# A change to a kernel

A Trainium2 kernel in raw Bass. Each change is traced through the code before it is run; then its result is given, and at the end why.

## The inputs

From the reference program:

~~~python
kernel_name = 'mk_adaln_d2_jaxref_r4_5ddfe7'
~~~

The reference program's inputs, by name, type and shape:

~~~text
L0_attn_x: float32 [16, 512, 256]
L0_attn_Wk: float32 [256, 256]
L0_attn_Wq: float32 [256, 256]
L0_attn_Wv: float32 [256, 256]
L0_attn_Wu: float32 [256, 256]
L0_attn_kln_w: float32 [16]
L0_attn_kln_b: float32 [16]
L0_attn_qln_w: float32 [16]
L0_attn_qln_b: float32 [16]
L0_ffn_w1_w: float32 [1024, 256]
L0_ffn_w1_s: float32 [1024]
L0_ffn_w2_w: float32 [1024, 256]
L0_ffn_w2_s: float32 [1024]
L0_ffn_h1_w: float32 [1024, 1024]
L0_ffn_h1_s: float32 [1024]
L0_ffn_h2_w: float32 [1024, 1024]
L0_ffn_h2_s: float32 [1024]
L0_ffn_w3_w: float32 [256, 1024]
L0_ffn_w3_s: float32 [256]
L0_c: float32 [16, 256]
L0_wmod: float32 [256, 1536]
L1_attn_W_in: float32 [256, 1024]
L1_attn_W_xproj: float32 [512, 96]
L1_attn_W_dt: float32 [64, 512]
L1_attn_b_dt: float32 [512]
L1_attn_A_log: float32 [512, 16]
L1_attn_D: float32 [512]
L1_attn_W_out: float32 [512, 256]
L1_ffn_weight: float32 [256, 256]
L1_ffn_bias: float32 [256]
L1_c: float32 [16, 256]
L1_wmod: float32 [256, 1536]
~~~

## The kernel

This version passes the check below. Parts that the changes do not touch are left out, as marked.

~~~python
from contextlib import ExitStack
import numpy as np
import concourse.bass as bass
from concourse import mybir
F32 = mybir.dt.float32
F32R = mybir.dt.float32r
I32 = mybir.dt.int32
ALU = mybir.AluOpType
ACT = mybir.ActivationFunctionType
AX = mybir.AxisListType
P = 128
D = 256
DC = D // P
T = 512
TT = T // P
HEADS = 16
HS = D // HEADS
# ... lines 18 to 22 left out
NS = 16
RANK = 64
FT = HM // 2 + 2 * HM + D // P
BC2 = RANK + 2 * NS
QB = 32
# ... lines 28 to 33 left out
def build(nc, a, y_fm, x2_store=None):
    B = a["x_fm"].shape[0] - 1
    ctx = ExitStack()
    with ctx:
# ... lines 38 to 49 left out
        wqk = sb("wqk", [P, DC, 2 * D])
        wv = sb("wv", [P, DC, D])
        wu = sb("wu", [P, DC, D])
# ... lines 53 to 55 left out
        wout = sb("wout", [P, IM, D])
        wdq = sb("wdq", [P, DC, D])
        bc_sel = sb("bc_sel", [P, 2 * NS], F32R)
# ... lines 59 to 65 left out
        a_neg = sb("a_neg", [P, IM, NS])
# ... lines 67 to 86 left out
        rest_flag = sb("rest_flag", [1, 1], I32)
# ... lines 88 to 104 left out
        REST = 7168
# ... lines 106 to 110 left out
        v_tok = part(REST + 4096, TT, D)
# ... lines 112 to 116 left out
        qk_n = part(REST + 14336, 2, 2 * D)
        rsum4 = part(REST + 15360, TT, P)
        qk_sq = part(REST + 15872, 2 * D)
# ... lines 120 to 122 left out
        PAIR = 2 * D // QB
        q_y, q_p, q_t1, q_t2, = (part(REST + 16384 + 512 * i, PAIR, QB) for i in range(4))
        z_s = part(REST + 16384, IM, T)
        xd_rows = part(REST + 18432, 2, PAIR, QB)
        x_dbl = part(REST + 19456, T)
        xd_t = part(REST + 18432, DC, T)
        sums = sb("sums", [P, TT, HEADS])
        row_min = sb("row_min", [P, TT * HEADS])
        qk_var = sb("qk_var", [P, 2 * HEADS])
        qk_rstd = sb("qk_rstd", [P, 2 * HEADS])
# ... lines 133 to 135 left out
        q_am = sb("q_am", [P, PAIR])
        q_sc = sb("q_sc", [P, PAIR])
# ... lines 138 to 142 left out
        set_pe, set_act, set_dve, set_pool = (sem(f"set_{e}") for e in ("pe", "act", "dve", "pool"))
# ... lines 144 to 172 left out
        tok_done, tok_copied, quantised, back_done, back_copied, ff_done, ff_added, out_ready, rotated = (
            sem(n) for n in ("tok_done", "tok_copied", "quantised", "back_done", "back_copied", "ff_done", "ff_added", "out_ready", "rotated"))
        def bcast_c(v, n=DC):
            return v[:, None, :].to_broadcast([P, n, T])
# ... lines 177 to 185 left out
        def dve_centre(dve, src, k, bk):
            dve.wait_ge(ln_mean, k)
            if k > 1:
                dve.wait_ge(ln_out, DC * (k - 1))
            dve.tensor_tensor(ln_x[:, :, :], src[:, :, :], bcast_c(bank(bk)), ALU.subtract).then_inc(ln_cent, 1)
        def dve_scale(dve, k):
            dve.wait_ge(ln_rstd, k)
            dve.tensor_tensor(ln_x[:, :, :], ln_x[:, :, :], bcast_c(ln_s[:, 1, :]), ALU.mult).then_inc(ln_norm, 1)
        def act_square(act, k):
            act.wait_ge(ln_cent, k)
            if k > 1:
                act.wait_ge(ln_norm, k - 1)
            act.activation(ln_s[:, :, :], ln_x[:, :, :], ACT.Square).then_inc(ln_sq, 1)
        def act_rstd(act, k, bk):
            act.wait_ge(ln_var, k)
            act.activation(ln_s[:, 0, :], bank(bk), ACT.Ln, bias=eps[:, 0:1]).then_inc(ln_log, 1)
            act.wait_ge(ln_log, k)
            act.activation(ln_s[:, 1, :], ln_s[:, 0, :], ACT.Exp, scale=-0.5).then_inc(ln_rstd, 1)
        def act_affine(act, dst, k, m, scale, shift):
            act.wait_ge(ln_norm, k)
            for c in range(DC):
# ... lines 207 to 242 stand in the diff
        wm = [part(REST + 2560 + i * DC * 6 * D, DC, 6 * D) for i in range(2)]
        c_in = part(REST + 128, 2, DC * B)
        a_log = part(REST + 256, IM * NS)
        qk_in = part(REST + 384, 4)
        grp = part(REST + 400, DC * 2 * D // HS)
        ffw = part(REST + 1024, DC * D // QB, QB)
        tmp_g = part(REST + 1536, 2 * 2 * DC * B)
        sel_in = part(REST + 2048, 2 * NS)
        SETUP_LOADS = [(ident, "ident"), (mean_mat, "mean_mat"), (causal, "causal"), (head_mask, "head_mask"),
                       (head_rows, "head_rows"), (wqk, "wqk"), (wv, "wv"), (wu, "wu"),
                       (win, "win"), (wxp, "wxp"), (wdt, "wdt"), (wout, "wout"), (s1, "s1"), (s2, "s2"), (sh1, "sh1"),
                       (sh2, "sh2"), (s3, "s3"), (ffb, "ffb"), (bdt, "bdt"), (d_skip, "d_skip")]
        def whole(t):
            return t[tuple(slice(None) for _ in t.shape)]
        with nc.Block() as block:
            n_set = len(SETUP_LOADS) + 8
            @block.sync
            def _(sp):
# ... lines 261 to 267 left out
                sp.dma_start(ffw.rearrange("p a b -> p (a b)"), a["ffw"]).then_inc(loaded, 16)
# ... lines 269 to 273 left out
            def _(act):
# ... lines 275 to 281 left out
                act.activation(wdq[:, :, :], ps[:, 2:2 + DC, 0:D], ACT.Copy).then_inc(set_act, 1)
                act.activation(bc_sel[:, :], sel_in, ACT.Copy).then_inc(set_act, 1)
            @block.tensor
            def _(pe):
                pe.wait_ge(loaded, 16 * n_set)
                pe.wait_ge(set_act, 1)
                for i in range(2):
                    for m in range(6 * DC):
                        for c in range(DC):
                            mm = pe.matmul(ps[:, i, m * B:(m + 1) * B], wm[i][:, c, m * P:(m + 1) * P],
                                           c_s[:, i, c * B:(c + 1) * B], start=(c == 0), stop=(c == DC - 1))
                    mm.then_inc(set_pe, 1)
                pe.wait_ge(set_dve, QN)
                for r in range(DC):
                    rows = ffw.rearrange("p a b -> p (a b)")
                    for c in range(DC):
                        mm = pe.transpose(ps[:, 2 + c, r * P:(r + 1) * P], rows[:, r * D + c * P:r * D + (c + 1) * P], ident[:, :])
                mm.then_inc(set_pe, 1)
            @block.gpsimd
            def _(pool):
                pool.memset(eps[:, :], LN_EPS).then_inc(set_pool, 1)
            @block.vector
# ... lines 304 to 310 stand in the diff
                dve.wait_ge(set_dve, QN + 1)
                dve.tensor_scalar(grp, grp, 1.0 / HS, None, ALU.mult).then_inc(set_dve, 1)
                dve.wait_ge(set_dve, QN + 2)
                dve.tensor_tensor(w_h, w_h, grp[:, :, None].to_broadcast([P, G, HS]), ALU.subtract).then_inc(set_dve, 1)
                dve.tensor_scalar(qkw[:, 0:2], qk_in[:, 0:2], -1.0 / float(np.sqrt(HS)), None, ALU.mult).then_inc(set_dve, 1)
                dve.tensor_copy(qkw[:, 2:4], qk_in[:, 2:4]).then_inc(set_dve, 1)
                dve.wait_ge(set_act, 2)
                dve.tensor_scalar(a_neg[:, :, :], a_neg[:, :, :], -1.0, None, ALU.mult).then_inc(set_dve, 1)
                n = QN + 6
                for i in range(2):
                    dve.wait_ge(set_act, 3 + i)
                    for at in (CA, CB):
                        v = mod[i][:, at:at + DC, :]
                        dve.tensor_scalar(v, v, 1.0, None, ALU.add).then_inc(set_dve, 1)
                        n += 1
                    for j, at in enumerate((GA, GB)):
                        v = mod[i][:, at:at + DC, :].rearrange("p a b -> p (a b)")
                        t = tmp_g[:, j * DC * B:(j + 1) * DC * B]
                        dve.tensor_scalar(t, v, 0.0, 2.0, ALU.is_ge, ALU.mult).then_inc(set_dve, 1)
                        dve.scalar_tensor_tensor(v, v, -1.0, v, ALU.mult, ALU.max).then_inc(set_dve, 1)
                        n += 2
                        dve.wait_ge(set_dve, n)
                        dve.tensor_scalar(v, v, 0.25, None, ALU.max).then_inc(set_dve, 1)
                        n += 1
                        dve.wait_ge(set_dve, n)
                        dve.scalar_tensor_tensor(v, t, -1.0, v, ALU.add, ALU.mult).then_inc(set_dve, 1)
                        n += 1
                        dve.wait_ge(set_dve, n)
        X, Y, Z = 6, 7, 5
        EARLY, SCAN_Q, SCAN_STEP = 4, 43, 7
# ... lines 341 to 344 left out
        STEPS = TT * (HEADS + 2)
        BACK_N = 2 * P
        def z_pe(pe, half):
            for m in (2 * half, 2 * half + 1):
                if m >= 2:
                    pe.wait_ge(z_ready, m - 1)
                for c in range(DC):
                    mm = pe.matmul(bank(X + m % 2), win[:, c, DI + m * P:DI + (m + 1) * P], h3[:, c, :], start=(c == 0), stop=(c == DC - 1))
                mm.then_inc(z_done, 1)
        def z_act(act, half):
            for m in (2 * half, 2 * half + 1):
                act.wait_ge(z_done, m + 1)
                act.activation(z_s[:, m, :], bank(X + m % 2), ACT.Silu).then_inc(z_ready, 1)
        def z_dve(dve, half):
            for m in (2 * half, 2 * half + 1):
                dve.wait_ge(z_ready, m + 1)
                dve.tensor_tensor(acc[:, m, :], acc[:, m, :], z_s[:, m, :], ALU.mult).then_inc(gated, 1)
        def side_pe(pe, q, fin, pre, k_fin, k_pre):
            if fin and q in (0, 2):
# ... lines 364 to 366 left out
                for k in range(IM):
                    mm = pe.matmul(bank(X + m), wout[:, k, m * P:(m + 1) * P], acc[:, k, :], start=(k == 0), stop=(k == IM - 1))
                mm.then_inc(out_done, 1)
            if pre and q == 1:
                pe_mean(pe, xb, k_pre, Z)
            if pre and q == 5:
                pe_var(pe, k_pre, Z)
            if fin and q == 9:
                pe.wait_ge(out_added, DC)
                pe_mean(pe, xc, k_fin, X)
            if fin and q == 14:
                pe_var(pe, k_fin, Y)
            if pre and q in (12, 14, 16, 18):
# ... lines 380 to 386 left out
            if pre and q == 21:
# ... lines 388 to 391 left out
            if fin and q in (21, 22):
                pe.wait_ge(ln_out, DC * k_fin)
                for t in (2 * (q - 21), 2 * (q - 21) + 1):
                    for c in range(DC):
                        mm = pe.transpose(bank(X + t // 2)[:, (t % 2) * D + c * P:(t % 2) * D + (c + 1) * P], h_ln[:, c, t * P:(t + 1) * P],
                                          ident[:, :])
                mm.then_inc(tok_done, 1)
            if pre and q in (25, 27, 29, 31):
# ... lines 400 to 406 left out
            if pre and q >= SCAN_Q:
                n, at = (q - SCAN_Q) // SCAN_STEP, (q - SCAN_Q) % SCAN_STEP
                if n < EARLY and at in (0, 4):
                    if at == 4:
                        pe.wait_ge(b_ready, IM * (n + 1))
                    elif n == 0:
# ... lines 413 to 415 left out
                    row = n if at == 0 else NS + n
                    pe.matmul(bank(Z), bc_sel[:, row:row + 1].to_broadcast([P, P]), bc_parts[:, :], start=True,
                              stop=True).then_inc(b_spread if at == 0 else c_spread, 1)
            if fin and q in (53, 54):
                pair = q - 53
                pe.wait_ge(quantised, QN * (pair + 1))
                rows = xd_rows[:, pair, :, :].rearrange("p a b -> p (a b)")
                for c in range(DC):
                    for t in range(2):
                        mm = pe.transpose(bank(X + pair)[:, c * BACK_N + t * P:c * BACK_N + (t + 1) * P],
                                          rows[:, t * D + c * P:t * D + (c + 1) * P], ident[:, :])
                mm.then_inc(back_done, 1)
            if fin and q in (59, 60):
                m = q - 59
                pe.wait_ge(back_copied, 2)
                for c in range(DC):
                    mm = pe.matmul(bank(X + m), wdq[:, c, m * P:(m + 1) * P], xd_t[:, c, :], start=(c == 0), stop=(c == DC - 1))
                mm.then_inc(ff_done, 1)
        def side_act(act, q, fin, pre, k_fin, k_pre):
            if pre and q == 3:
                act_square(act, k_pre)
            if pre and q == 7:
                act_rstd(act, k_pre, Z)
            if pre and q == 10:
                act_affine(act, h3, k_pre, m1, CA, SA)
            if fin and q == 12:
                act_square(act, k_fin)
            if fin and q == 16:
                act_rstd(act, k_fin, Y)
            if fin and q == 19:
                act_affine(act, h_ln, k_fin, m2, CB, SB)
            if pre and q in (13, 15, 17, 19):
# ... lines 448 to 450 left out
            if pre and q == 22:
# ... lines 452 to 454 left out
            if fin and q in (23, 24):
                pair = q - 23
                act.wait_ge(tok_done, pair + 1)
                act.activation(xd_rows[:, pair, :, :].rearrange("p a b -> p (a b)"), bank(X + pair), ACT.Copy).then_inc(tok_copied, 1)
            if pre and q == 33:
                act.wait_ge(dt_min, IM)
                act.activation(dt, dt, ACT.Exp).then_inc(dt_exp, 1)
            if pre and q == 35:
                act.wait_ge(dt_exp, 1)
                act.activation(dt, dt, ACT.Ln, bias=1.0).then_inc(dt_log, 1)
            if pre and q >= SCAN_Q:
                n, at = (q - SCAN_Q) // SCAN_STEP, (q - SCAN_Q) % SCAN_STEP
# ... lines 467 to 472 left out
            if fin and q in (56, 57):
                pair = q - 56
                act.wait_ge(back_done, 2)
                act.activation(xd_t[:, :, pair * BACK_N:(pair + 1) * BACK_N], bank(X + pair).rearrange("p (c t) -> p c t", c=DC),
                               ACT.Copy).then_inc(back_copied, 1)
            if fin and q in (63, 64):
# ... lines 479 to 481 left out
        def side_dve(dve, q, fin, pre, k_fin, k_pre):
            if pre and q == 2:
                dve_centre(dve, xb, k_pre, Z)
            if pre and q == 9:
                dve_scale(dve, k_pre)
            if fin and q in (3, 4):
                m = q - 3
                dve.wait_ge(out_done, m + 1)
                dve.scalar_tensor_tensor(xc[:, m, :], bank(X + m), m2[:, GA + m:GA + m + 1], xc[:, m, :], ALU.mult,
                                         ALU.add).then_inc(out_added, 1)
            if fin and q == 11:
                dve_centre(dve, xc, k_fin, X)
            if fin and q == 18:
                dve_scale(dve, k_fin)
            if pre and q == 23:
                dve.wait_ge(xd_copied, 2)
                dve.tensor_tensor(bc_parts[BC2:P, :], bank(Z)[BC2:P, :], bc_parts[BC2:P, :].bitcast(F32), ALU.subtract).then_inc(xd_split, 1)
            if fin and 25 <= q < 25 + 2 * QN:
# ... lines 500 to 506 stand in the diff
                dve.tensor_scalar(dt[:, m, :], bank(Z), bdt[:, m:m + 1], 0.0, ALU.add, ALU.min).then_inc(dt_min, 1)
            if pre and q == 37:
                dve.wait_ge(dt_log, 1)
                dve.tensor_scalar(dt, dt, 0.001, 0.1, ALU.max, ALU.min).then_inc(dt_ready, 1)
            if pre and 38 <= q < 38 + IM:
                m = q - 38
                dve.wait_ge(dt_ready, 1)
                dve.tensor_tensor(u[:, m, :], dt[:, m, :], acc[:, m, :], ALU.mult).then_inc(u_ready, 1)
            if pre and q >= SCAN_Q:
                n, at = (q - SCAN_Q) // SCAN_STEP, (q - SCAN_Q) % SCAN_STEP
                for m in (0, 1) if at % 2 else (2, 3):
                    s = IM * n + m
                    if n >= EARLY:
                        pass
                    elif at in (1, 2):
                        dve.wait_ge(b_spread, n + 1)
                        dve.wait_ge(u_ready, m + 1)
                        if s >= IM:
                            dve.wait_ge(acc_done, s - IM + 1)
                        dve.tensor_tensor(early_h(s), u[:, m, :], bank(Z), ALU.mult).then_inc(b_ready, 1)
                    elif at in (3, 4):
                        dve.wait_ge(a_ready, s + 1)
                        dve.wait_ge(b_ready, s + 1)
                        dve.tensor_tensor_scan(early_h(s), early_a(s), early_h(s), 0.0, ALU.mult, ALU.add).then_inc(scanned, 1)
                    elif at in (5, 6):
                        dve.wait_ge(c_spread, n + 1)
                        dve.wait_ge(scanned, s + 1)
                        dve.tensor_tensor(early_h(s), early_h(s), bank(Z), ALU.mult).then_inc(y_ready, 1)
            if fin and q in (61, 62):
                m = q - 61
# ... lines 537 to 543 stand in the diff
                    pool.tensor_scalar(acc[:, m, :], acc[:, m, :], d_skip[:, m:m + 1], None, ALU.mult).then_inc(acc_init, 1)
            if pre and q >= SCAN_Q:
                n, at = (q - SCAN_Q) // SCAN_STEP, (q - SCAN_Q) % SCAN_STEP
                if n < EARLY and at in (5, 6):
                    for m in (2 * (at - 5), 2 * (at - 5) + 1):
                        s = IM * n + m
                        pool.wait_ge(y_ready, s + 1)
                        if n == 0:
                            pool.wait_ge(acc_init, m + 1)
                        else:
                            pool.wait_ge(acc_done, s - IM + 1)
                        pool.tensor_tensor(acc[:, m, :], acc[:, m, :], early_h(s), ALU.add).then_inc(acc_done, 1)
        def side_sync(sp, b, fin):
            if fin:
                sp.wait_ge(out_ready, DC)
                sp.dma_start(y_fm[b - 2], xc[:, :, :]).then_inc(stored, 16)
                sp.wait_ge(stored, 16)
        stage = part(0, 3, HM * P)
# ... lines 562 to 584 left out
        def split_dve(dve, q):
            t = q // 3
            if t < FT and q % 3 == 1:
# ... lines 588 to 590 left out
                dve.tensor_tensor(wrest[:, t % 2, :], stage[:, t % 3, :], wring[:, t % 3, :].bitcast(F32), ALU.subtract).then_inc(w_split, 1)
            if t < FT and q % 3 == 2:
                dve.wait_ge(w_split, t + 1)
                dve.tensor_reduce(rest_max[:, t:t + 1], wrest[:, t % 2, :].bitcast(F32), AX.X, ALU.max,
                                  apply_absolute_value=True).then_inc(w_measured, 1)
# ... lines 596 to 598 left out
        def find_flag():
            with nc.Block() as block:
                @block.sync
                def _(sp):
                    first_tiles(sp)
                @block.vector
                def _(dve):
                    dve.tensor_reduce(rest_col[:, :], rest_max[:, :], AX.X, ALU.max).then_inc(w_measured, 1)
                    dve.wait_ge(flag_turned, 1)
                    dve.tensor_reduce(rest_one[:, :], bank(0)[0:1, 0:P], AX.X, ALU.max).then_inc(w_measured, 1)
                    dve.wait_ge(w_measured, FT + 2)
                    dve.tensor_scalar(rest_flag[:, :], rest_one[:, :], 0.0, None, ALU.is_gt).then_inc(w_measured, 1)
                    dve.wait_ge(w_measured, FT + 3)
                @block.tensor
                def _(pe):
                    pe.wait_ge(w_measured, FT + 1)
                    pe.transpose(bank(0)[0:1, 0:P], rest_col[:, :], ident[:, :]).then_inc(flag_turned, 1)
            return nc.values_load(rest_flag[0:1, 0:1], engines=(mybir.EngineType.PE, mybir.EngineType.SP), min_val=0, max_val=1)
# ... lines 617 to 622 stand in the diff
                act.activation(q_t[:, :, t * P:(t + 1) * P], src[:, 0:DC, :], ACT.Identity, bias=qkw[:, 1:2], scale=qkw[:, 0:1]).then_inc(qt_ready, 1)
                act.activation(k_t[:, :, t * P:(t + 1) * P], src[:, DC:2 * DC, :], ACT.Identity, bias=qkw[:, 3:4], scale=qkw[:, 2:3]).then_inc(kt_ready, 1)
            def copy_turned(eng, g, j, copy):
                eng.wait_ge(turned, TT * g + j + 1)
                if g >= 2:
                    eng.wait_ge(pv_done, TT * (g - 2) + j + 1)
                n = T - j * P
                copy(probs_t[:, g % 2, KB_AT[j]:KB_AT[j] + n], bank(2 + j % 2)[:, 0:n]).then_inc(evac[j % 2], 1)
            with nc.Block() as block:
                @block.sync
                def _(sp):
                    if first:
                        split_sync(sp)
                    elif att:
                        first_tiles(sp)
                    side_sync(sp, b, fin)
                @block.gpsimd
                def _(pool):
                    if att:
                        pool.memset(v_win.rearrange("p a b c -> p (a b c)"), 0.0).then_inc(vwin_clear, 1)
                        pool.memset(rsum4, 0.0).then_inc(rsum_clear, 1)
                        pool.wait_ge(vwin_clear, 1)
                        pool.wait_ge(v_copied, TT)
                    def head(h):
                        w = h % HC
                        if h >= HC:
                            pool.wait_ge(pv_done, TT * (h - HC + 1))
                        pool.tensor_copy(v_win[:, w, :, w * HS:(w + 1) * HS], v_tok[:, :, h * HS:(h + 1) * HS]).then_inc(v_ready, 1)
                        if h == 0:
                            pool.wait_ge(qt_ready, TT)
                        if h >= 4:
                            pool.wait_ge(scores_done, TT * (h - 3))
                        pool.tensor_scalar(q_mask[:, h % 4, :], q_t[:, h // HC, :], head_mask[:, w:w + 1], None,
                                           ALU.mult).then_inc(q_masked, 1)
                    for h in range(3 if att else 0):
                        head(h)
# ... lines 659 to 665 stand in the diff
                        if fin:
                            for half in range(2):
                                z_pe(pe, half)
                        for q in range(STEPS):
                            side_pe(pe, q, *side)
                        return
                    if fin:
                        z_pe(pe, 0)
                    pe.wait_ge(att_in, DC)
                    for t in range(TT + 1):
                        if t < TT:
                            if t >= 2:
                                pe.wait_ge(qk_normed, t - 1)
                                pe.wait_ge(qk_squared, t - 1)
                                pe.wait_ge(v_copied, t - 1)
                            for c in range(DC):
                                pe.matmul(bank(t % 2), h_ln[:, c, t * P:(t + 1) * P], wqk[:, c, :], start=(c == 0), stop=(c == DC - 1))
                            for c in range(DC):
                                mm = pe.matmul(bank(2 + t % 2)[:, 0:D], h_ln[:, c, t * P:(t + 1) * P], wv[:, c, :],
                                               start=(c == 0), stop=(c == DC - 1))
                            mm.then_inc(qkv_done, 1)
                        if fin and t == 2:
# ... lines 688 to 696 left out
                    for h in range(HEADS + 2):
                        if h < HEADS:
                            pe.wait_ge(q_masked, h + 1)
                        for j in range(TT):
                            if h < HEADS:
# ... lines 702 to 706 left out
                            if 1 <= h <= HEADS:
# ... lines 708 to 712 left out
                                elif g >= 1:
# ... lines 714 to 743 left out
                def _(act):
                    if not att:
                        if fin:
                            for half in range(2):
                                z_act(act, half)
                        for q in range(STEPS):
# ... lines 750 to 758 left out
                    for t in range(TT):
# ... lines 760 to 763 left out
                        act.activation(v_tok[:, t, :], bank(2 + t % 2)[:, 0:D], ACT.Copy).then_inc(v_copied, 1)
                        act.wait_ge(qk_summed, t + 1)
                        if t >= 1:
                            act.wait_ge(qk_normed, t)
                        act.activation(qk_rstd[:, :], qk_var[:, :], ACT.Ln, bias=eps[:, 0:1]).then_inc(qk_logged, 1)
                        act.wait_ge(qk_logged, t + 1)
                        act.activation(qk_rstd[:, :], qk_rstd[:, :], ACT.Exp, scale=-0.5).then_inc(qk_rstd_ready, 1)
                        if t >= 1:
                            qk_columns(act, t - 1)
                        if fin and t in (0, 2):
                            z_act(act, t // 2)
                    qk_columns(act, TT - 1)
                    for h in range(HEADS + 2):
                        for j in range(TT):
                            if h < HEADS:
                                n = TT * h + j
                                if n == TT * (HC + 2):
                                    copy_out(0)
                                act.wait_ge(min_ready, n + 1)
                                if h >= 2 and j == 0:
                                    act.wait_ge(turned, TT * (h - 1))
# ... lines 785 to 791 stand in the diff
                                split_act(act, TT * h + j)
                    copy_out(1)
                    act.wait_ge(rsum_turned, 1)
                    act.activation(rsum_t, bank(0), ACT.Copy).then_inc(rsum_copied, 1)
                @block.vector
                def _(dve):
                    n = 0
                    picks = [(att, m0, 0, b), (pre, m1, 1, b - 1), (fin, m2, 1, b - 2)]
                    for on, dst, layer, at in picks:
                        if on:
                            src = mod[layer][:, :, at:at + 1] if isinstance(at, int) else mod[layer][:, :, bass.ds(at, 1)]
                            dve.tensor_copy(dst[:, :], src.rearrange("p a b -> p (a b)")).then_inc(mod_ready, 1)
                            n += 1
                    dve.wait_ge(mod_ready, n)
                    if att:
                        dve.tensor_tensor(g3[:, :], m0[:, GB:GB + DC], s3[:, :], ALU.mult).then_inc(mod_ready, 1)
                        n += 1
                    if fin:
                        dve.tensor_tensor(gbias[:, :], m2[:, GB:GB + DC], ffb[:, :], ALU.mult).then_inc(mod_ready, 1)
                        n += 1
                    dve.wait_ge(mod_ready, n)
                    if not att:
                        if fin:
                            for half in range(2):
                                z_dve(dve, half)
                        for q in range(STEPS):
                            side_dve(dve, q, *side)
                        return
                    for t in range(TT):
                        dve.wait_ge(qk_squared, t + 1)
                        if t >= 1:
                            dve.wait_ge(qk_logged, t)
                        dve.tensor_reduce(qk_var[:, :], qk_sq.rearrange("p (h s) -> p h s", s=HS), AX.X, ALU.add).then_inc(qk_summed, 1)
                        dve.wait_ge(qk_rstd_ready, t + 1)
                        if t >= 2:
                            dve.wait_ge(qk_turned, t - 1)
                        dve.tensor_tensor(qk_n[:, t % 2, :].rearrange("p (h s) -> p h s", s=HS),
                                          bank(t % 2).rearrange("p (h s) -> p h s", s=HS),
                                          qk_rstd[:, :, None].to_broadcast([P, 2 * HEADS, HS]), ALU.mult).then_inc(qk_normed, 1)
                        if fin and t in (0, 2):
                            z_dve(dve, t // 2)
                    for h in range(HEADS + 2):
                        for j in range(TT):
                            if h < HEADS:
                                n = TT * h + j
                                dve.wait_ge(scores_done, n + 1)
# ... lines 838 to 844 stand in the diff
                                split_dve(dve, TT * h + j)
                        if h == HEADS - 1:
                            dve.wait_ge(exp_done, TT * HEADS)
                            dve.wait_ge(rsum_clear, 1)
                            dve.reciprocal(rsum4[:, :, 0:HEADS], sums[:, :, :]).then_inc(rsum_ready, 1)
                    dve.wait_ge(rsum_spread, 1)
                    for c in range(DC):
                        dve.wait_ge(o_copied, c + 1)
                        dve.tensor_tensor(o_t[:, c, :], o_raw[c], bank(2 + c), ALU.mult).then_inc(o_normed, 1)
                    for m in range(DC):
                        dve.wait_ge(att_out, m + 1)
                        dve.scalar_tensor_tensor(xa[:, m, :], bank(m), m0[:, GA + m:GA + m + 1], xn[:, m, :], ALU.mult,
                                                 ALU.add).then_inc(att_added, 1)
        UNITS = 3 * HM + DC
        def part_b(b, ffn, scan, k_ffn, k_next, has_rest):
            first = EARLY if scan else 0
            def shares(n):
                i, of = n - first, NS - 1 - first
                return range(UNITS * i // of, min(UNITS, UNITS * (i + 1) // of)) if ffn else ()
# ... lines 864 to 868 left out
            with nc.Block() as block:
# ... lines 870 to 887 left out
                def _(pe):
                    def product(bk, r, at, src, K, fresh=None):
                        for k in range(K):
                            if k == K - 1:
                                with pe.If(has_rest > 0):
                                    pe.wait_ge(rest_loaded[r % 2], 16 * (r // 2 + 1))
                                    for i in range(K):
                                        if fresh is not None:
# ... lines 896 to 899 left out
                            if fresh is not None:
# ... lines 901 to 905 left out
                    def unit(n):
                        if n < HM:
                            if n >= 2:
                                pe.wait_ge(gated_up, n - 1)
                            r = n // 2
                            if n % 2 == 0:
                                pe.wait_ge(w_loaded[r % 3], 16 * (r // 3 + 1))
                            for i in range(2):
                                mm = product(4 + 2 * (n % 2) + i, r, ((n % 2) * 2 + i) * DC * P, h_parts, DC)
                            mm.then_inc(up_done, 1)
                        else:
                            m = n - HM
                            r = m + HM // 2
                            if m in (0, 1, 2, 3):
                                pe.wait_ge(gated_up, HM - 1 if m < 2 else HM)
                            if m >= 4:
                                pe.wait_ge(gelu_done, 2 * (m - 3))
                            src = hid_b if HM <= m < 2 * HM else hid_a
                            pe.wait_ge(w_loaded[r % 3], 16 * (r // 3 + 1))
                            mm = product(4 + m % 4, r, 0, src, HM, HM * (m // HM) if m % HM == 0 else None)
                            mm.then_inc(mid_done, 1)
                    def spread(n):
                        for which in range(2):
                            row = which * NS + n
                            mm = pe.matmul(bank(2 * (n % 2) + which), bc_sel[:, row:row + 1].to_broadcast([P, P]), bc_parts[:, :],
                                           start=True, stop=True)
                        mm.then_inc(bc_done, 1)
                    if scan:
                        spread(first)
# ... lines 935 to 939 left out
                    for n in range(first, NS):
                        if scan and n + 1 < NS:
                            if n > first:
                                pe.wait_ge(y_ready, IM * n)
                            spread(n + 1)
                        for j in shares(n):
                            unit(j)
# ... lines 947 to 951 left out
                def _(act):
                    def unit(n):
                        if n < HM:
                            act.wait_ge(up_done, n + 1)
                            if n >= 2:
                                act.wait_ge(gated_up, n - 1)
                            act.activation(gate[:, n % 2, :], bank(4 + 2 * (n % 2)), ACT.Silu, scale=s1[:, n:n + 1]).then_inc(gate_ready, 1)
                            if n >= 1:
                                round_up(n - 1)
                        elif n < 3 * HM:
                            if n == HM:
                                round_up(HM - 1)
                            m = n - HM
                            act.wait_ge(mid_done, m + 1)
                            act.wait_ge(hid_split, n - 3)
                            dst, s = (hid_b, sh1) if m < HM else (hid_a, sh2)
                            for to in (dst[0][:, m % HM, :], full[n % 4]):
                                act.activation(to, bank(4 + m % 4), ACT.Gelu, scale=s[:, m % HM:m % HM + 1]).then_inc(gelu_done, 1)
# ... lines 970 to 972 left out
                    def decay(n):
                        for m in range(IM):
                            s = IM * n + m
                            if s >= IM * first + 6:
# ... lines 977 to 979 left out
                    if scan:
                        decay(first)
# ... lines 982 to 988 left out
                    for n in range(first, NS):
                        if scan and n + 1 < NS:
                            decay(n + 1)
                        for j in shares(n):
                            unit(j)
                        if n == first + 2:
                            act.activation(xc[:, :, :], xb[:, :, :], ACT.Copy).then_inc(rotated, 1)
                    if ffn:
                        act_square(act, k_next)
                        act_rstd(act, k_next, 7)
                        act.wait_ge(ffn_added, DC)
                        act.wait_ge(rotated, 1)
                        act.activation(xb[:, :, :], xa[:, :, :], ACT.Copy).then_inc(rotated, 1)
                @block.vector
                def _(dve):
                    def unit(n):
                        if n < HM:
                            dve.wait_ge(gate_ready, n + 1)
                            if n >= 4:
                                dve.wait_ge(hid_split, n - 3)
                            dve.scalar_tensor_tensor(full[n % 4], bank(5 + 2 * (n % 2)), s2[:, n:n + 1], gate[:, n % 2, :],
                                                     ALU.mult, ALU.mult).then_inc(gated_up, 1)
                        elif n >= 3 * HM:
                            m = n - 3 * HM
# ... lines 1013 to 1019 stand in the diff
                            s = IM * n + m
# ... lines 1021 to 1048 stand in the diff
                        if n >= 3 * HM:
                            return
                        if n < HM:
                            pool.wait_ge(up_rounded, n + 1)
                        else:
                            pool.wait_ge(gelu_done, 2 * (n - HM + 1))
                        to = hid_b if HM <= n < 2 * HM else hid_a
                        pool.tensor_tensor(to[1][:, n % HM, :], full[n % 4], to[0][:, n % HM, :].bitcast(F32), ALU.subtract).then_inc(hid_split, 1)
                    if ffn:
                        for c in range(DC):
                            pool.wait_ge(h_rounded, c + 1)
                            pool.tensor_tensor(h_parts[1][:, c, :], h_ln[:, c, :], h_parts[0][:, c, :].bitcast(F32), ALU.subtract).then_inc(h_split, 1)
                    for n in range(first, NS):
                        if scan:
                            for m in range(IM):
                                s = IM * n + m
                                pool.wait_ge(y_ready, s + 1)
                                if s >= IM:
                                    pool.wait_ge(acc_done, s - IM + 1)
                                pool.tensor_tensor(acc[:, m, :], acc[:, m, :], hb[:, s % 8, :], ALU.add).then_inc(acc_done, 1)
                        for j in shares(n):
                            unit(j)
# ... lines 1071 to 1075 left out
        def one_pass(b, att, fin, pre, has_rest=None):
            n = iter(range(1, 5))
            k_pre, k_fin, k_ffn, k_next = (next(n) if on else None for on in (pre, fin, att, att))
            part_a(b, att, fin, pre, (k_fin, k_pre), first=has_rest is None)
            if has_rest is None:
                has_rest = find_flag()
            if att or pre:
                part_b(b, att, pre, k_ffn, k_next, has_rest)
# ... lines 1084 to 1090 left out
        with nc.Block() as block:
# ... lines 1092 to 1096 left out
            def _(dve):
                dve_centre(dve, xn, 1, 6)
                dve_scale(dve, 1)
# ... lines 1100 to 1114 left out
def kernel(**inputs):
# ... lines 1116 to 1145 left out
    a["ffw"] = rows_in(g["L1_ffn_weight"], DC).reshape(P, -1)
# ... lines 1147 to 1149 left out
    a["bc_sel"] = ((part == RANK + np.arange(2 * NS)) | (part == BC2 + np.arange(2 * NS))).astype(f)
    a["mean_mat"] = np.full((P, P), 1.0 / D, f)
# ... lines 1152 to 1163 left out
    return np.ascontiguousarray(got.transpose(0, 3, 2, 1)).reshape(B, T, D)
~~~

## The check

Each version is built for the chip and then run in the instruction-level simulator with its race detector on. The run must end, and the outputs must be finite and agree with the reference within bounds. A version can fail by a data race, a semaphore race, a deadlock, NaN or inf, wrong values, a read of memory that it has not written, or a refusal by the build. The simulator fills memory that was never written with NaN and refuses most reads of bytes that still belong to an earlier tile.

## Change 1, to the kernel above

~~~diff
--- before.py
+++ after.py
@@ -207,36 +207,37 @@
                 act.activation(dst[:, c, :], ln_x[:, c, :], ACT.Identity, bias=m[:, shift + c:shift + c + 1],
                                scale=m[:, scale + c:scale + c + 1]).then_inc(ln_out, 1)
         QN = 13
-        def dve_quant(dve, rows, G, own, n, i):
+        Q_POOL = (3, 8, 11, 12)
+        def quant(eng, rows, G, own, n, i):
             y, p2, t1, t2 = (v[:, 0:G, :] for v in (q_y, q_p, q_t1, q_t2))
             if i > 0:
-                dve.wait_ge(own, n + i)
+                eng.wait_ge(own, n + i)
             if i == 0:
-                ins = dve.tensor_reduce(q_am[:, 0:G], rows, AX.X, ALU.max, apply_absolute_value=True)
+                ins = eng.tensor_reduce(q_am[:, 0:G], rows, AX.X, ALU.max, apply_absolute_value=True)
             elif i == 1:
-                ins = dve.tensor_scalar(q_sc[:, 0:G], q_am[:, 0:G], 1.0 / 7.5, 1e-30, ALU.mult, ALU.max)
+                ins = eng.tensor_scalar(q_sc[:, 0:G], q_am[:, 0:G], 1.0 / 7.5, 1e-30, ALU.mult, ALU.max)
             elif i == 2:
-                ins = dve.reciprocal(q_am[:, 0:G], q_sc[:, 0:G])
+                ins = eng.reciprocal(q_am[:, 0:G], q_sc[:, 0:G])
             elif i == 3:
-                ins = dve.tensor_tensor(y, rows, q_am[:, 0:G, None].to_broadcast([P, G, QB]), ALU.mult)
+                ins = eng.tensor_tensor(y, rows, q_am[:, 0:G, None].to_broadcast([P, G, QB]), ALU.mult)
             elif i == 4:
-                ins = dve.tensor_scalar(p2.bitcast(I32), y.bitcast(I32), 0x7F800000, None, ALU.bitwise_and)
+                ins = eng.tensor_scalar(p2.bitcast(I32), y.bitcast(I32), 0x7F800000, None, ALU.bitwise_and)
             elif i == 5:
-                ins = dve.tensor_scalar(p2, p2, 1.0, None, ALU.max)
+                ins = eng.tensor_scalar(p2, p2, 1.0, None, ALU.max)
             elif i == 6:
-                ins = dve.scalar_tensor_tensor(t1, p2, 1.5 * 2.0 ** 20, y, ALU.mult, ALU.add)
+                ins = eng.scalar_tensor_tensor(t1, p2, 1.5 * 2.0 ** 20, y, ALU.mult, ALU.add)
             elif i == 7:
-                ins = dve.scalar_tensor_tensor(t1, p2, -1.5 * 2.0 ** 20, t1, ALU.mult, ALU.add)
+                ins = eng.scalar_tensor_tensor(t1, p2, -1.5 * 2.0 ** 20, t1, ALU.mult, ALU.add)
             elif i == 8:
-                ins = dve.tensor_tensor(t2, t1, y, ALU.subtract)
+                ins = eng.tensor_tensor(t2, t1, y, ALU.subtract)
             elif i == 9:
-                ins = dve.scalar_tensor_tensor(t2, t2, 16.0, p2, ALU.mult, ALU.is_ge)
+                ins = eng.scalar_tensor_tensor(t2, t2, 16.0, p2, ALU.mult, ALU.is_ge)
             elif i == 10:
-                ins = dve.scalar_tensor_tensor(t2, t2, 0.125, p2, ALU.mult, ALU.mult)
+                ins = eng.scalar_tensor_tensor(t2, t2, 0.125, p2, ALU.mult, ALU.mult)
             elif i == 11:
-                ins = dve.tensor_tensor(t1, t1, t2, ALU.subtract)
+                ins = eng.tensor_tensor(t1, t1, t2, ALU.subtract)
             else:
-                ins = dve.tensor_tensor(rows, t1, q_sc[:, 0:G, None].to_broadcast([P, G, QB]), ALU.mult)
+                ins = eng.tensor_tensor(rows, t1, q_sc[:, 0:G, None].to_broadcast([P, G, QB]), ALU.mult)
             ins.then_inc(own, 1)
         c_t = part(REST + 0, DC, B)
         c_s = part(REST + 64, 2, DC * B)
@@ -304,7 +305,7 @@
             def _(dve):
                 dve.wait_ge(loaded, 16 * n_set)
                 for i in range(QN):
-                    dve_quant(dve, ffw, DC * D // QB, set_dve, 0, i)
+                    quant(dve, ffw, DC * D // QB, set_dve, 0, i)
                 w_h = wqk[:, :, :].rearrange("p c (h s) -> p (c h) s", s=HS)
                 G = DC * 2 * D // HS
                 dve.tensor_reduce(grp, w_h, AX.X, ALU.add).then_inc(set_dve, 1)
@@ -500,7 +501,8 @@
                 pair, i = (q - 25) // QN, (q - 25) % QN
                 if i == 0:
                     dve.wait_ge(tok_copied, pair + 1)
-                dve_quant(dve, xd_rows[:, pair, :, :], PAIR, quantised, QN * pair, i)
+                if i not in Q_POOL:
+                    quant(dve, xd_rows[:, pair, :, :], PAIR, quantised, QN * pair, i)
             if pre and q in (26, 28, 30, 32):
                 m = (q - 26) // 2
                 dve.wait_ge(dt_done, m + 1)
@@ -537,7 +539,11 @@
                 dve.wait_ge(ff_done, m + 1)
                 dve.scalar_tensor_tensor(xc[:, m, :], bank(X + m), m2[:, GB + m:GB + m + 1], xc[:, m, :], ALU.mult,
                                          ALU.add).then_inc(ff_added, 1)
-        def side_pool(pool, q, pre):
+        def side_pool(pool, q, fin, pre):
+            if fin and 25 <= q < 25 + 2 * QN:
+                pair, i = (q - 25) // QN, (q - 25) % QN
+                if i in Q_POOL:
+                    quant(pool, xd_rows[:, pair, :, :], PAIR, quantised, QN * pair, i)
             if pre and q == SCAN_Q:
                 for m in range(IM):
                     pool.wait_ge(u_ready, m + 1)
@@ -617,6 +623,7 @@
         def part_a(b, att, fin, pre, ks, first=False):
             k_fin, k_pre = ks
             side = (fin, pre, k_fin, k_pre)
+            busy = SCAN_Q // TT if pre else STEPS
             def qk_columns(act, t):
                 act.wait_ge(qk_turned, t + 1)
                 src = bank(4 + t % 2).rearrange("p (j n) -> p j n", j=4)
@@ -659,7 +666,7 @@
                     for q in range(STEPS):
                         if att and q % TT == 0 and q // TT + 3 < HEADS:
                             head(q // TT + 3)
-                        side_pool(pool, q, pre)
+                        side_pool(pool, q, fin, pre)
                 @block.tensor
                 def _(pe):
                     if not att:
@@ -785,7 +792,7 @@
                                 act.activation(probs[:, h % 2, TRI[j]:TRI[j + 1]], bank(n % 2)[:, 0:(j + 1) * P], ACT.Exp,
                                                bias=row_min[:, n:n + 1], scale=-1.0,
                                                accum_out=sums[:, j, h:h + 1]).then_inc(exp_done, 1)
-                            if 1 <= h <= HEADS and j in (1, 2):
+                            if 1 <= h <= HEADS and j in ((0, 1, 2) if h >= busy else (1, 2)):
                                 copy_turned(act, h - 1, j, act.copy)
                             side_act(act, TT * h + j, *side)
                             if first:
@@ -838,7 +845,7 @@
                                 w = (j + 1) * P
                                 dve.tensor_tensor_reduce(bank(n % 2)[:, 0:w], bank(n % 2)[:, 0:w], causal[:, T - w:T], 1.0, 3.0e38,
                                                          ALU.add, ALU.min, row_min[:, n:n + 1]).then_inc(min_ready, 1)
-                            if 1 <= h <= HEADS and j in (0, 3):
+                            if 1 <= h <= HEADS and j in ((3,) if h >= busy else (0, 3)):
                                 copy_turned(dve, h - 1, j, dve.tensor_copy)
                             side_dve(dve, TT * h + j, *side)
                             if first:
@@ -1013,7 +1020,7 @@
                             dve.wait_ge(mid_done, 2 * HM + m + 1)
                             dve.scalar_tensor_tensor(xa[:, m, :], bank(4 + m), g3[:, m:m + 1], xa[:, m, :], ALU.mult,
                                                      ALU.add).then_inc(ffn_added, 1)
-                    def state(n, between=None):
+                    def state(n, works):
                         dve.wait_ge(bc_done, n - first + 1)
                         bn, cn = bank(2 * (n % 2)), bank(2 * (n % 2) + 1)
                         for m in range(IM):
@@ -1021,28 +1028,39 @@
                             if s >= IM * first + 8:
                                 dve.wait_ge(acc_done, s - 7)
                             dve.tensor_tensor(hb[:, s % 8, :], u[:, m, :], bn, ALU.mult).then_inc(b_ready, 1)
+                        works(0)
                         for m in range(IM):
                             s = IM * n + m
                             dve.wait_ge(a_ready, s + 1)
                             dve.wait_ge(b_ready, s + 1)
                             dve.tensor_tensor_scan(hb[:, s % 8, :], a_bar[:, s % 6, :], hb[:, s % 8, :], 0.0, ALU.mult,
                                                    ALU.add).then_inc(scanned, 1)
-                        if between is not None:
-                            dve_scale(dve, between)
+                        works(1)
                         for m in range(IM):
                             s = IM * n + m
                             dve.wait_ge(scanned, s + 1)
                             dve.tensor_tensor(hb[:, s % 8, :], hb[:, s % 8, :], cn, ALU.mult).then_inc(y_ready, 1)
+                        works(2)
                     for n in range(first, NS):
                         k = {first: k_ffn, NS - 1: k_next}.get(n) if ffn else None
+                        late = list(shares(n - 1)) if n > first else []
+                        def works(i, n=n, k=k, late=late):
+                            if k is not None and i == 1:
+                                dve_scale(dve, k)
+                            if n == NS - 1:
+                                if i == 2:
+                                    for j in late:
+                                        unit(j)
+                            else:
+                                for j in late[i:] if i == 2 else late[i:i + 1]:
+                                    unit(j)
                         if k is not None:
                             dve_centre(dve, xa if n == first else xn, k, 4 if n == first else 6)
                         if scan:
-                            state(n, k)
-                        elif k is not None:
-                            dve_scale(dve, k)
-                        for j in shares(n):
-                            unit(j)
+                            state(n, works)
+                        else:
+                            for i in range(3):
+                                works(i)
                 @block.gpsimd
                 def _(pool):
                     def unit(n):
~~~

### Trace

1. Hunks in order.
 - `dve_quant` becomes `quant(eng, ...)`, and `Q_POOL = (3, 8, 11, 12)` is new. It touches `q_y`, `q_p`, `q_t1`, `q_t2`, `q_am`, `q_sc`, the rows and semaphore `own`.
 - The setup call is renamed and still passes `dve` with `set_dve`.
 - `side_dve` skips the stages in `Q_POOL`.
 - `side_pool` gains `fin` and issues those stages on `xd_rows` with semaphore `quantised`.
 - `busy` is added: 43 // 4 = 10 if `pre`, else STEPS = 4 * 18 = 72.
 - The `side_pool` call passes `fin`.
 - The j = 0 `copy_turned` moves from DVE to ACT for h >= busy (bank 2, `evac[0]`, `probs_t`).
 - `state(n, works)`: FFN units of share n-1 now run inside state n, around the scan.

2. Operand legality of the Pool stages. Stages 3, 8, 11 and 12 are all `tensor_tensor` on parts of SBUF: `rows`, `q_am`, `q_y`, `q_t1`, `q_t2`, `q_sc`. None names a `bank`, so the Trainium skill's rule on PSUM (GpSimd has no access) is not touched. Setup keeps all 13 stages on DVE, so `set_dve` counts are unchanged. Closed.

3. First data reaching Pool. `xd_rows[pair]` is written by ACT (`tok_copied`). Stage 0 on DVE waits `tok_copied >= pair+1`, and Pool's stage 3 waits `quantised >= n + 3`, so the chain ACT, DVE 0, 1, 2, Pool 3 holds. `q_y` overlays `z_s` (both at REST+16384). `z_s` is read by DVE in `z_dve`, well before DVE stages 0 to 2, whose increments Pool waits for. Closed by `eng.wait_ge(own, n + i)`.

4. Trace of `quantised`, pair 0, n = 0.
 - q = 25, 26, 27: DVE stages 0, 1, 2 bring it to 3.
 - q = 28: Pool stage 3 waits 3 and brings 4.
 - q = 29 to 32: DVE stages 4 to 7 bring 8; stage 4 waits 4.
 - q = 33: Pool stage 8 waits 8 and brings 9.
 - q = 34, 35: DVE stages 9 and 10 bring 11; stage 9 waits 9.
 - q = 36: Pool stage 11 waits 11.
 - q = 37: Pool stage 12 waits 12.
 Inside the pair, each stage waits for the one before it.

5. The pair boundary. Is DVE's stage 0 of pair 1 ordered after Pool's stages 11 and 12 of pair 0? At q = 38, i = 0, and the code has `if i > 0:` before the wait, so stage 0 does not wait on `own`. Its only printed wait is `dve.wait_ge(tok_copied, pair + 1)`, that is 2, met by ACT from q = 24. It then runs `tensor_reduce` and `ins.then_inc(own, 1)`. In the old code all 13 stages sat on the DVE queue, and stage 0 of pair 1 was queued behind stage 12. Now the last DVE stage of pair 0 is stage 10.

6. Could another wait order it? Between q = 35 and q = 38 DVE waits `scores_done` up to 39, for h = 9. PE needs `q_masked >= 10` there, and Pool's `head(9)` stands at q = (9 - 3) * 4 = 24, ahead of Pool's quant stages at 36 and 37. So that wait says nothing of them. With `pre`, DVE also meets `dt_log` and `dt_ready`, from ACT and DVE over `dt`; those printed lines name no Pool result. With `att` false the loop is bare `side_dve` calls, with still fewer waits. No printed line closes the gap.

7. Consequence. After stage 10 `quantised` is 11. Two increments are now free of each other: Pool's stage 11, and DVE's stage 0 of pair 1. If the DVE one lands first, the value is 12 and Pool's stage 12 wait (`>= 12`) is met while stage 11 may not have finished. Stage 12 reads `t1`, which stage 11 writes. So the wait can be met by either of two increments. The same holds at PE's `pe.wait_ge(quantised, QN * (pair + 1))`: 13 can be reached by stages 0 to 11 plus stage 0 of pair 1, without stage 12 of pair 0 having written `rows`. Even when timing favours Pool, the increments stay unordered.

8. Data side of the same gap. Stage 0 of pair 1 writes `q_am`; its last pair 0 reader is Pool stage 3, before DVE stage 4's wait of 4. It reads `xd_rows` pair 1, which pair 0 does not touch. Stage 1 writes `q_sc`, waiting 14, which needs all thirteen of pair 0 plus its own stage 0. So the DVE side overwrites nothing early; the fault lies in the count.

9. `copy_turned` for h >= 10. ACT takes j = 0, 1, 2 and DVE j = 3. Each copy waits `turned >= TT*g + j + 1` and increments `evac[j % 2]` as before; `evac[0]` was shared by DVE (j = 0) and ACT (j = 2) already, and now gets both from ACT. PE's wait on `evac` is in the left-out lines. ACT's exp for (h, 0) is queued before its copy, so PE's scores are not starved. No fault seen.

10. `works`. State n+1 runs the units of share n; PE issues `spread(n + 1)` before those units and ACT `decay(n + 1)` before its own, so nothing they await lies behind state n+1's `y_ready`. DVE's `acc_done >= s - 7` reaches back two states, ahead of the Pool units of the previous share. The last share is `range(UNITS, UNITS)`, empty, so no unit is lost. At NS - 1 the centre comes before the late units; PE's mean is in left-out lines. No cycle seen in what is printed.

11. Weighing. The fault of steps 5 to 7 is present in every pass with `fin`, whatever the schedule: Pool's wait for 12 on `quantised` can be met by unordered increments of two engines. A stale read of `t1` follows from it, but only on some timings. The forecast is a semaphore race on `quantised`, at the boundary between pair 0 and pair 1.

Verdict before the run: it fails with a semaphore race (chance of passing: 4 in 100).

### Result

The version failed with a semaphore race.

~~~text
SemaphoreRace: DVE (I-8344) increments semaphore 200:quantised from 13 to 14 and is not ordered after Pool (I-6937)'s wait for it >= 12, which can be met by Pool (I-6935) (incremented it to 12) and also by this update: on hardware the wait may pass after either.
~~~

## Trying a fix

Steps 5 to 7 found this fault. DVE (I-8344), 13 to 14, is stage 0 of pair 1; Pool (I-6937)'s wait for 12 is stage 12 of pair 0, and Pool (I-6935), which brings 12, is stage 11. Stage 0 needs a wait for 13.

~~~diff
--- before.py
+++ after.py
@@ -502,4 +502,6 @@
                 if i == 0:
                     dve.wait_ge(tok_copied, pair + 1)
+                    if pair > 0:
+                        dve.wait_ge(quantised, QN * pair)
                 if i not in Q_POOL:
                     quant(dve, xd_rows[:, pair, :, :], PAIR, quantised, QN * pair, i)
~~~

Count 13 needs stage 12, which Pool issues behind its wait for 12, so the DVE increment follows that wait. It also follows every increment that PE's wait for 13 counts. DVE at q = 38 now waits for Pool at q = 37, which needs only earlier DVE work, so no cycle shows. No count changes. The remaining risk is a second fault in `works` or the moved copies, parts of which rest on left-out lines. Chance of passing: 85 in 100.

The patched version passed the check.

The run confirms that the wait for 13 closes the reported race; the version was not run on a chip. It cures the fault and keeps the Pool stages. It gives up the overlap of DVE's stage 0 of pair 1 with Pool's stages 11 and 12. The forecast says that Pool at q = 37 "needs only earlier DVE work", but `head(12)`, queued ahead, also waits for `scores_done`, which PE increments.

## Why change 1 failed

By the semaphore rule that the race detector applies, an increment that a wait did not count, but that could stand in for one that it counted, must be ordered after that wait or after the increments that it counted. Before the change, one DVE queue issued all 26 stages, which put stage 0 of the second pair behind stage 12 of the first.

A chip can likely be harmed (not run). The reported wait alone is mild, since a Q7 core finishes its share of stage 11 before starting 12. But in a `fin` pass with neither `att` nor `pre`, PE's `pe.wait_ge(quantised, QN * (pair + 1))` can be met at 13 without stage 12, and PE can transpose unfinished rows. With `pre`, PE's `b_ready` wait at q = 47 needs DVE instructions queued after stage 1 of pair 1, which waits for 14. With `att`, PE's `q_masked` wait for 14 follows `head(13)`, queued after stage 12.

The trace in hindsight. Steps 5 to 7 decided it: the unguarded stage 0 at q = 38, the missing order, and the count of 12 that two increments can meet. Step 11 goes too far in saying that a stale read of `t1` follows: stages 11 and 12 are both on Pool over the same partitions, so each Q7 core finishes its own part of `t1` before it reads it, and step 7's hint of the same is no more than the mild case above. Step 7 did not test PE's count of 13 against the `att` path, where `q_masked` orders it, or the `pre` path, where `b_ready` does; it stands for a pass with neither. Step 9 left PE's `evac` wait, and step 10 PE's mean, to left-out lines; the patched version keeps both changes and passes, which settles them for the simulator. The PE hazard of step 7 is removed by the same wait.

To carry over. When stages of a counted chain move from one queue to a second engine, check the stage at each round's boundary: a first stage with no wait on the shared semaphore may have relied on queue order, and unless another wait orders it, its increment can now stand in for one still owed.
